# A change to a kernel

A Trainium2 kernel in raw Bass. Each change is traced through the code before it is run; then its result is given, and at the end why.

## The inputs

From the reference program:

~~~python
kernel_name = 'mk_prb_d1_jaxref_r8_5b882e'
~~~

The reference program's inputs, by name, type and shape:

~~~text
L0_attn_x: float32 [16, 256, 128]
L0_attn_Wq: float32 [128, 128]
L0_attn_bq: float32 [128]
L0_attn_Wk: float32 [128, 128]
L0_attn_bk: float32 [128]
L0_attn_Wv: float32 [128, 128]
L0_attn_bv: float32 [128]
L0_attn_Wo: float32 [128, 128]
L0_attn_bo: float32 [128]
L0_attn_phase_modulators: float32 [16, 16]
L0_attn_interference_weights: float32 [16]
L0_ffn_gate_w: float32 [8, 128]
L0_ffn_w1: float32 [8, 128, 512]
L0_ffn_b1: float32 [8, 512]
L0_ffn_w2: float32 [8, 512, 128]
L0_ffn_b2: float32 [8, 128]
~~~

## The kernel

This version passes the check below. Parts that the changes do not touch are left out, as marked.

~~~python
import numpy as np
import concourse.bass as bass
from concourse import mybir
from contextlib import ExitStack
def attention_and_experts(nc, x, Wq, bq, Wk, bk, Wv, bv, Wo, bo, phase, weights, gate_w, w1, b1, w2, b2, out):
    f32, bf16, i32 = mybir.dt.float32, mybir.dt.bfloat16, mybir.dt.int32
    ALU, ACT, AX = mybir.AluOpType, mybir.ActivationFunctionType, mybir.AxisListType
    ds = bass.ds
    BATCH, SEQ, D = x.shape
    W, H = phase.shape
    HD = D // H
    E, _, DFF = w1.shape
    P = 128
    TOK = BATCH * SEQ
    TILES = TOK // P
    QT = SEQ // P
    SIDES = 2
    SIDE_B = BATCH // SIDES
    SIDE_TILES = TILES // SIDES
    SIDE_TOK = TOK // SIDES
    UNITS = SIDES * H
    BLK = QT * SEQ
    COLS = SIDE_B * BLK
    BANK = 512
# ... lines 25 to 28 left out
    SCALE = 1.0 / np.sqrt(HD)
# ... lines 30 to 32 left out
    PROD = PARTS * PARTS * HD
    MAXROW = 96
    STACK = MAXROW + PARTS
    VC = 32
    OC = HD + 1
    SLOTS = VC // OC
    LEAD = (SLOTS - 1) * OC
    GR = 4
    OTW = (BANK // P) * GR
# ... lines 42 to 50 left out
    TB = BANK // P
    NQ = TOK // BANK
    NQ_SIDE = NQ // SIDES
    CHUNKS = 4
    CH = TILES // CHUNKS
    WH = W // 2
# ... lines 57 to 59 left out
    with ctx:
        def sb(name, shape, dt=f32):
            return ctx.enter_context(nc.sbuf_tensor(name, shape, dt))
        def sem(name):
            return ctx.enter_context(nc.semaphore(name))
        ident = sb("ident", [P, P])
# ... lines 66 to 68 left out
        one_col = sb("one_col", [P, 1])
        order8, ebase = sb("order8", [P, E]), sb("ebase", [P, E])
        token_row = sb("token_row", [P, TILES])
# ... lines 72 to 76 left out
        iw_s = sb("iw_s", [P, W])
        cw = sb("cw", [P, UNITS * W])
        base = sb("base", [P, TILES, D])
        xnT = sb("xnT", [P, TOK])
        heads = xnT
        region = sb("region", [P, TOK])
        xn = region[:, :].rearrange("p (t d) -> p t d", d=D)
        Vall = sb("Vall", [P, UNITS * SIDE_TILES * HD])
# ... lines 85 to 87 left out
        PARTW = PARTS * BANK // 2
# ... lines 89 to 91 left out
        rest = [work[:, 2 * PARTW + i * BANK:2 * PARTW + (i + 1) * BANK] for i in range(2)]
# ... lines 93 to 99 left out
        lg = sb("lg", [P, 6, TILES * E])
        maskb = sb("maskb", [P, TILES * E], bf16)
        r = sb("r", [P, 10, TILES])
        idx_scatter, idx_gather = sb("idx_scatter", [P, TILES], i32), sb("idx_gather", [P, TILES], i32)
        Qs = [sb(f"Qs{i}", [P, SIDE_TOK], bf16) for i in range(2)]
        Ks = [sb(f"Ks{i}", [P, SIDE_TOK], bf16) for i in range(2)]
# ... lines 106 to 118 stand in the diff
        nm_rows = sb("nm_rows", [PARTS * SIDE_TILES, P], bf16)
        flag = sb("flag", [1, 1], i32)
# ... lines 121 to 126 stand in the diff
        small_in, const_ready = sem("small_in"), sem("const_ready")
        SMALL = 8 * 16
        def over(a, n):
            return a.unsqueeze(2).to_broadcast([P, a.shape[1], n])
        def load_stack(sp, u, par, c0=0, n=SIDE_TOK, done=None):
            rows = parts_dram[:, :, :, :, :].rearrange("k s f i c -> k (s f) i c")
            q, k = (rows[kind, ds(u * HD, HD), :, ds(c0, n)] for kind in range(2))
            (d_step, _), (i_step, _), (c_step, _) = k.ap
            to = slice(0, n) if done else slice(c0, c0 + n)
            sp.dma_start(Ks[par][0:PROD, to], bass.AP(k.tensor, k.offset, [[0, PARTS], [i_step, HD * PARTS], [c_step, n]])
                         ).then_inc(done or stack_in[par], 16)
            for i in range(PARTS):
                qi = q[:, i, :]
                sp.dma_start(Qs[par][i * PARTS * HD:(i + 1) * PARTS * HD, to],
                             bass.AP(qi.tensor, qi.offset, [[d_step, HD], [0, PARTS], [c_step, n]])).then_inc(done or stack_in[par], 16)
        def store_parts(sp, m):
            n, kind = m // 2, m % 2
            col = (n % NQ_SIDE) * BANK
            src = part0[m] if n < NQ_SIDE else part[m % 2]
            sp.dma_start(parts_dram[kind, n // NQ_SIDE, :, :, col:col + BANK], src).then_inc(parts_out[m // 4 if n < NQ_SIDE else m % 2], 16)
        def v_to_tiles(n, bank):
            side, ts = n // NQ_SIDE, (n % NQ_SIDE) * TB
            size = H * SIDE_TILES * HD
            dst = Vall[:, side * size:(side + 1) * size].rearrange("p (h t d) -> p t h d", h=H, d=HD)
            return nc.vector.tensor_tensor(dst[:, ts:ts + TB, :, :], bank[:, :].rearrange("p (t h d) -> p t h d", h=H, d=HD),
                                           bv_s[:, :].rearrange("p (h d) -> p h d", d=HD).unsqueeze(1).to_broadcast([P, TB, H, HD]), ALU.add)
        setup = ExitStack()
        with setup:
# ... lines 155 to 161 left out
            phase_s = scratch(W * H)
            ph = scratch(4 * W * H).rearrange("p (a b) -> p a b", a=4)
            stats = scratch(6 * TILES).rearrange("p (t s) -> p t s", s=6)
# ... lines 165 to 181 left out
            with nc.Block() as block:
                @block.sync
                def _(sp):
                    xv = x.rearrange("b (t p) d -> p (b t) d", p=P)
                    for c in range(CHUNKS):
                        sp.dma_start(base[:, c * CH:(c + 1) * CH, :], xv[:, c * CH:(c + 1) * CH, :]).then_inc(x_in[c], 16)
                        if c == 0:
                            for dst, src in ((wq_s, Wq), (wk_s, Wk)):
                                sp.dma_start(dst[:, :], src).then_inc(wqk_in, 16)
                    sp.dma_start(phase_s, phase.rearrange("w h -> (w h)").partition_broadcast(P)).then_inc(small_in, 16)
                    sp.dma_start(brow[:, 0:D], bq.rearrange("(a d) -> a d", a=1)).then_inc(small_in, 16)
                    sp.dma_start(brow[:, D:2 * D], bk.rearrange("(a d) -> a d", a=1)).then_inc(small_in, 16)
                    sp.dma_start(iw_s[:, :], weights.partition_broadcast(P)).then_inc(small_in, 16)
# ... lines 195 to 198 left out
                    for dst, src in ((wv_s, Wv), (wo_s, Wo)):
                        sp.dma_start(dst[:, :], src).then_inc(w_in, 16)
# ... lines 201 to 215 left out
                def _(pool):
                    pool.memset(one_col[:, :], 1.0).then_inc(root_table, 1)
                    pool.memset(zeros, 0.0).then_inc(const_ready, 1)
                    pool.memset(ident[:, :], 0.0).then_inc(pool_const, 1)
# ... lines 220 to 230 left out
                    for i in range(2):
                        pool.memset(Vst_blocks[i][:, :, HD:OC], 1.0).then_inc(pool_const, 1)
# ... lines 233 to 249 left out
                    nc.gpsimd.tensor_tensor(wsq[:, 0:D], wq_s[:, :], wq_s[:, :], ALU.mult).then_inc(w_squared, 1)
                    nc.gpsimd.tensor_tensor(wsq[:, D:2 * D], wk_s[:, :], wk_s[:, :], ALU.mult).then_inc(w_squared, 1)
# ... lines 252 to 269 left out
                def _(act):
                    act.dma_start(bq_s[:, :], bq.rearrange("(d a) -> d a", a=1)).then_inc(bias_in, 16)
                    act.dma_start(bk_s[:, :], bk.rearrange("(d a) -> d a", a=1)).then_inc(bias_in, 16)
                    def root(c, n=1):
                        act.wait_ge(var_ready, c + n)
                        s = slice(c * CH, (c + n) * CH)
                        nc.scalar.activation(ln[:, 1, s], ln[:, 0, s], ACT.Sqrt).then_inc(root_ready, 1)
# ... lines 277 to 279 left out
                    def copy_xT(n):
                        act.wait_ge(xT_made, n + 1)
                        nc.scalar.activation(xnT[:, n * BANK:(n + 1) * BANK], banks[n % 2][:, :], ACT.Copy).then_inc(xT_copied, 1)
# ... lines 283 to 308 left out
                def _(dve):
# ... lines 310 to 319 left out
                    def moments(c):
# ... lines 321 to 324 left out
                        nc.vector.tensor_scalar(ln[:, 0, s], mv[:, s, 1], EPS, None, ALU.add).then_inc(var_ready, 1)
                    def inverse_root(c, n=1):
# ... lines 327 to 330 left out
                        link(nc.vector.scalar_tensor_tensor(ln[:, 4, s], ln[:, 3, s], -0.5, ln[:, 0, s], ALU.mult, ALU.mult))
                        nc.vector.scalar_tensor_tensor(ln[:, 5, s], ln[:, 4, s], 1.5, ln[:, 2, s], ALU.add, ALU.mult).then_inc(rstd_ready, 1)
                    def normalise(c):
                        inverse_root(c)
                        dve.wait_ge(rstd_ready, c + 1)
                        for t in range(c * CH, (c + 1) * CH):
                            nc.vector.tensor_scalar(xn[:, t, :], base[:, t, :], mv[:, t, 0:1], ln[:, 5, t:t + 1],
                                                    ALU.subtract, ALU.mult).then_inc(xn_ready, 1)
# ... lines 339 to 344 left out
                    def rest_of(m):
# ... lines 346 to 348 left out
                        nc.vector.scalar_tensor_tensor(rest[m % 2], banks[2 + m % 4][:, :], (bq_s, bk_s)[m % 2][:, :],
                                                       part0[m][:, 0, :], ALU.add, ALU.subtract).then_inc(rest1, 1)
# ... lines 351 to 367 left out
                    link(nc.vector.scalar_tensor_tensor(bound[:, 2 * D:4 * D], brow, -1.0, brow, ALU.mult, ALU.max))
                    link(nc.vector.tensor_tensor(brow, bound[:, 0:2 * D], bound[:, 2 * D:4 * D], ALU.add))
                    link(nc.vector.reduce_max(one[:, 0:2], brow.rearrange("a (k p) -> a k p", p=D), AX.X))
                    link(nc.vector.tensor_tensor(one[:, 2:3], one[:, 0:1], one[:, 1:2], ALU.mult))
                    link(nc.vector.tensor_scalar(one[:, 3:4], one[:, 2:3], SCALE * HD, S_PLAIN, ALU.mult, ALU.is_lt))
                    link(nc.vector.tensor_copy(flag[:, :], one[:, 3:4]))
                @block.tensor
                def _(pe):
                    def turn_x(n):
# ... lines 377 to 379 left out
                        for i in range(TB):
                            ins = nc.tensor.transpose(banks[n % 2][:, i * P:(i + 1) * P], xn[:, n * TB + i, :], ident[:, :])
# ... lines 382 to 385 left out
                    for n in range(NQ_SIDE):
                        pe.wait_ge(xT_copied, n + 1)
                        for kind, w in enumerate((wq_s, wk_s)):
# ... lines 389 to 391 left out
                            nc.tensor.matmul(banks[2 + m % 4][:, :], w[:, :], xnT[:, n * BANK:(n + 1) * BANK],
# ... lines 393 to 396 left out
                    nc.tensor.matmul(banks[6][0:1, 0:2 * D], one_col[:, :], wsq, start=True, stop=True).then_inc(norms_made, 1)
# ... lines 398 to 405 left out
                    nc.tensor.transpose(banks[0][:, 0:E * FCH], gb_rows[:, 0, :], ident[0:E * FCH, 0:E * FCH])
                    nc.tensor.transpose(banks[0][:, E * FCH:E * FCH + E], gb_rows[0:E, 1, :], ident[0:E, 0:E]).then_inc(gb_turned, 1)
        att = ExitStack()
        with att:
            def asem(name):
                return att.enter_context(nc.semaphore(name))
            rows_in = [asem(f"rows_in{i}") for i in range(2)]
# ... lines 413 to 422 stand in the diff
                "route", "gate_in", "gate_exp", "mask_ready", "index_ready"))
            scattered, pool_comb, base_ready = asem("scattered"), asem("pool_comb"), asem("base_ready")
            gathered = [asem(f"gathered{c}") for c in range(CHUNKS)]
            fc_in = [asem(f"fc_in{i}") for i in range(2)]
            fc_out, stored0 = asem("fc_out"), asem("stored0")
            LOGITS = NQ_SIDE
# ... lines 429 to 433 left out
            def pool_side1(pool):
                for t in range(SIDE_TILES, TILES):
                    nc.gpsimd.tensor_scalar(xn[:, t, :], base[:, t, :], mv[:, t, 0:1], ln[:, 5, t:t + 1],
                                            ALU.subtract, ALU.mult).then_inc(xn1_ready, 1)
            def pe_side1(pe, w):
                if w < W // 2:
# ... lines 440 to 445 left out
                    for q in range(TB):
                        ins = nc.tensor.transpose(x_bank[c % 2][:, q * P:(q + 1) * P], xn[:, (NQ_SIDE + c) * TB + q, :], ident[:, :])
                    ins.then_inc(x_made, 1)
                else:
                    if w == W // 2:
                        pe.wait_ge(x_read, LOGITS)
                    share = TILES // (W // 2)
# ... lines 453 to 456 left out
            def dve_side1(dve, w):
                if w < W // 2 and w % 2 == 0:
# ... lines 459 to 461 left out
                    nc.vector.tensor_copy(xnT[:, n * BANK:(n + 1) * BANK], x_bank[c % 2][:, :]).then_inc(x_read, 1)
            def pe_qkv(pe, par, w):
                c4, phase_ = w // (W // 4), w % 4
                if phase_ == 0:
# ... lines 466 to 469 left out
                    nc.tensor.matmul(x_bank[i % 2][:, :], (wq_s, wk_s)[j % 2][:, :], xnT[:, n * BANK:(n + 1) * BANK],
# ... lines 471 to 479 left out
            def dve_qkv(dve, par, w):
# ... lines 481 to 484 left out
                if phase_ == 0:
                    dve.wait_ge(x_made, i + 1)
                    dve.wait_ge(parts_out[j % 2], 16 * (NQ_SIDE + j // 2))
                    nc.vector.tensor_scalar(p_[:, 0, :], x_bank[i % 2][:, :], (bq_s, bk_s)[j % 2][:, :], None, ALU.add).then_inc(part_step, 1)
                    dve.wait_ge(part_step, 2 * j + 1)
                    nc.vector.scalar_tensor_tensor(r_, x_bank[i % 2][:, :], (bq_s, bk_s)[j % 2][:, :], p_[:, 0, :],
                                                   ALU.add, ALU.subtract).then_inc(x_read, 1)
# ... lines 492 to 507 left out
            def pe_routing(pe, w):
                if w == 6:
                    pe.wait_ge(mask_ready, 1)
                    pe.wait_ge(x_read, C0)
                    for i, before in enumerate((below_b, ones_b)):
                        nc.tensor.matmul(x_bank[i][:, 0:TILES * E], before[:, :], maskb[:, :], start=True, stop=True).then_inc(x_made, 1)
            def dve_routing(dve, w):
# ... lines 515 to 521 left out
                if w == 0:
                    dve.wait_ge(x_made, C0)
                    nc.vector.tensor_copy(lg[:, 5, :], x_bank[LOGITS % 2][:, 0:TILES * E]).then_inc(x_read, 1)
                if w == 4:
                    dve.wait_ge(x_read, C0)
                    link(nc.vector.reduce_max(r[:, 0, :], g[5], AX.X))
                    nc.vector.tensor_tensor(g[0], g[5], over(r[:, 0, :], E), ALU.subtract).then_inc(gate_in, 1)
# ... lines 529 to 534 left out
                if w == 6:
# ... lines 536 to 539 left out
                    nc.vector.tensor_copy(lg[:, 0, E:TILES * E], x_bank[1][:, 0:(TILES - 1) * E]).then_inc(x_read, 2)
# ... lines 541 to 561 left out
                if w == 15:
# ... lines 563 to 565 left out
                    nc.vector.tensor_tensor(r[:, 0, :], r[:, 3, :], r[:, 6, :], ALU.mult).then_inc(index_ready, 1)
            links = {4: 2, 5: 2, 6: 2, 7: 2, 8: 2, 9: 2, 10: 2, 11: 2, 12: 3, 13: 4, 14: 5, 15: 1}
            ROUTED = [sum(links.get(v, 0) for v in range(w)) for w in range(W)]
            def act_gate(act):
                act.wait_ge(gate_in, 1)
                nc.scalar.activation(lg[:, 1, :], lg[:, 0, :], ACT.Exp).then_inc(gate_exp, 1)
            HALF_CH = CH // 2
            def pool_scatter(pool, c, after=None):
                if c == 0:
                    pool.wait_ge(index_ready, 3)
                for t in range(c * HALF_CH, (c + 1) * HALF_CH):
                    if after is not None:
                        pool.wait_ge(exp_done, after + 2 * (t % HALF_CH))
                    pool.indirect_dma_start(out=slots_dram, out_offset=bass.IndirectOffsetOnAxis(
                        ap=idx_scatter[:, t:t + 1], axis=0), in_=xn[:, t, :], in_offset=None).then_inc(scattered, 16)
            def sp_expert_in(sp, e, par):
                sp.dma_start(e_x[par], slots_dram[ds(e * CAP, CAP), :].rearrange("(t p) d -> p t d", p=P)).then_inc(fc_in[par], 16)
                w1_rows = w1.rearrange("e d f -> (e d) f")
                w2_rows = w2.rearrange("e f d -> (e f) d")
                sp.dma_start(e_w1[par], w1_rows[ds(e * D, D), :]).then_inc(fc_in[par], 16)
                sp.dma_start(e_w2[par], w2_rows[ds(e * DFF, DFF), :].rearrange("(f p) d -> p f d", p=P)).then_inc(fc_in[par], 16)
                sp.dma_start(e_b2[par][:, :], b2.rearrange("e d -> (e d)")[ds(e * D, D)].partition_broadcast(P)).then_inc(fc_in[par], 16)
            def sp_expert_out(sp, e):
                sp.wait_ge(x_read, (e + 1) * EI + X0)
                sp.dma_start(expert_dram[ds(e * CAP, CAP), :].rearrange("(t p) d -> p t d", p=P), e_o).then_inc(fc_out, 16)
            def pe_expert(pe, e, pair_e, par, w):
# ... lines 592 to 600 left out
                elif w < 2 + 2 * FCH:
                    f, half = (w - 2) // 2, (w - 2) % 2
# ... lines 603 to 613 left out
            def dve_expert(dve, e, par, w):
# ... lines 615 to 621 left out
                elif w < 2 + 2 * FCH:
                    f, half = (w - 2) // 2, (w - 2) % 2
# ... lines 624 to 632 left out
            def pool_gather(pool, c, after=None):
                if c == 0:
                    pool.wait_ge(fc_out, 16 * (E + 1))
                for t in range(c * HALF_CH, (c + 1) * HALF_CH):
                    if after is not None:
                        pool.wait_ge(exp_done, after + 2 * (t % HALF_CH))
# ... lines 639 to 641 left out
            def pool_combine(pool, c):
                s = slice(c * CH, (c + 1) * CH)
                nc.gpsimd.tensor_tensor(base[:, s, :], base[:, s, :], bo_s[:, :].unsqueeze(1).to_broadcast([P, CH, D]),
                                        ALU.add).then_inc(pool_comb, 1)
                pool.wait_ge(gathered[c], 16 * CH)
                nc.gpsimd.tensor_tensor(got[:, s, :], got[:, s, :], over(r[:, 0, s], D), ALU.mult).then_inc(pool_comb, 1)
                pool.wait_ge(pool_comb, 2 * (c + 1))
                nc.gpsimd.tensor_tensor(base[:, s, :], base[:, s, :], got[:, s, :], ALU.add).then_inc(base_ready, 1)
            hv = heads[:, :].rearrange("p (t f) -> p t f", f=D)
            hT0 = region[:, 0:BANK]
            OUT_STEPS = W // 2
            def pe_output(pe, n, w):
                i = XO + 2 * n
                if w == 0:
                    pe.wait_ge(x_read, i)
                    for q in range(TB):
                        ins = nc.tensor.transpose(x_bank[0][:, q * P:(q + 1) * P], hv[:, n * TB + q, :], ident[:, :])
# ... lines 659 to 664 left out
            def dve_output(dve, n, w):
# ... lines 666 to 670 left out
                if w == 2:
                    dve.wait_ge(x_made, i + 2)
                    b = base[:, n * TB:(n + 1) * TB, :]
                    nc.vector.tensor_tensor(b, b, x_bank[1][:, :].rearrange("p (t d) -> p t d", d=D), ALU.add).then_inc(x_read, 1)
# ... lines 675 to 680 left out
            def load_rows(sp, u, par):
                sp.wait_ge(nm_copied, u + 2)
                for i in range(PARTS):
                    sp.dma_start(Qs[par][MAXROW + i:MAXROW + i + 1, :].rearrange("a (t c) -> a t c", c=P),
                                 nm_rows[i * SIDE_TILES:(i + 1) * SIDE_TILES, :]).then_inc(rows_in[par], 16)
# ... lines 686 to 692 left out
            def pe_scores(pe, no, par, p, rr):
                pe.wait_ge(sc_read, no + p + 1)
                for qt in range(QT):
                    ins = nc.tensor.matmul(sc_bank[rr][:, qt * SEQ:(qt + 1) * SEQ], Qs[par][0:PROD, ds(p * SEQ + qt * P, P)],
                                           Ks[par][0:PROD, ds(p * SEQ, SEQ)], start=True, stop=True)
                ins.then_inc(sc_made, 1)
            def dve_scores(dve, no, par, p, rr):
                dve.wait_ge(sc_made, no + p + 1)
                nc.vector.reduce_max(negmax[par][:, ds(p * QT, QT)], sc_bank[rr][:, :].rearrange("p (t k) -> p t k", k=SEQ),
# ... lines 702 to 705 left out
            def transposed_products(par, p, rr):
                for kt in range(QT):
                    ins = nc.tensor.matmul(sc_bank[rr][:, kt * SEQ:(kt + 1) * SEQ], Ks[par][0:STACK, ds(p * SEQ + kt * P, P)],
                                           Qs[par][0:STACK, ds(p * SEQ, SEQ)], start=True, stop=True)
                ins.then_inc(sc_made, 1)
            def dve_transposed(dve, no, par, p, rr):
                dve.wait_ge(sc_made, no + p + 1)
                nc.vector.tensor_copy(T[par][:, ds(p * BANK, BANK)], sc_bank[rr][:, :]).then_inc(sc_read, 1)
            def dve_split(dve, no, u, par):
                n = SIDE_TILES
                dve.wait_ge(sc_read, no + SIDE_B + 2)
                dve.wait_ge(nm_turned, u + 1)
                nc.vector.tensor_copy(nm_parts[:, 0:n], negmax[par][:, :]).then_inc(split, 1)
                dve.wait_ge(split, 4 * u + 1)
                nc.vector.tensor_tensor(nm_rest[:, :], negmax[par][:, :], nm_parts[:, 0:n], ALU.subtract).then_inc(split, 1)
                dve.wait_ge(split, 4 * u + 2)
                nc.vector.tensor_copy(nm_parts[:, n:2 * n], nm_rest[:, :]).then_inc(split, 1)
                dve.wait_ge(split, 4 * u + 3)
                nc.vector.tensor_tensor(nm_parts[:, 2 * n:3 * n], nm_rest[:, :], nm_parts[:, n:2 * n], ALU.subtract).then_inc(split, 1)
            def pe_turn_max(pe, u):
                pe.wait_ge(split, 4 * u + 4)
                pe.wait_ge(nm_copied, u + 1)
                nc.tensor.transpose(bank_b[:, 0:P], nm_parts[:, :], identb[:, :]).then_inc(nm_turned, 1)
            def dve_turn_max(dve, pair, par):
                u = 2 * pair + par
                if not (isinstance(pair, int) and u == 0):
                    dve.wait_ge(rows_in[1 - par], ROWS * (pair + par))
                dve.wait_ge(nm_turned, u + 2)
                nc.vector.tensor_copy(nm_rows[:, :], bank_b[0:PARTS * SIDE_TILES, 0:P]).then_inc(nm_copied, 1)
            def pe_products(pe, u, par, w, rr):
                q = GROUP_OF[w]
                slot, bank = w - FIRST_OF[q], pv_bank[q % 2]
                opens, closes = slot == 0, w == LAST_OF[q]
                pe.wait_ge(v_staged, u + 1)
                pe.wait_ge(exp_done, u * W + w + 1)
                if opens:
                    pe.wait_ge(pv_copied, u * GROUPS + q + 1)
                for half in range(2):
                    for kt in range(QT):
                        for j in range(GR):
                            blk = (2 * j + half) * QT + kt
                            at = LEAD + blk * VC - slot * OC
                            ins = nc.tensor.matmul(bank[VC * j:VC * (j + 1), half * SEQ:(half + 1) * SEQ], Vst[par][:, at:at + VC],
                                                   Pr[rr][:, blk * SEQ:(blk + 1) * SEQ], start=opens and half == 0 and kt == 0,
                                                   stop=closes and half == 1 and kt == QT - 1)
                ins.then_inc(pv_done, 1)
            def dve_products(dve, u, q):
                dve.wait_ge(pv_done, u * W + LAST_OF[q] + 1 + 2)
                dve.wait_ge(turned, u * GROUPS + q + 1)
# ... lines 755 to 806 stand in the diff
            FIRST_OF = (0, 3, 6, 8, 11, 14)
            LAST_OF = (2, 5, 7, 10, 13, 15)
# ... lines 809 to 819 stand in the diff
                for phase, w0, w1_ in (PHASES0 if first else PHASES):
                    for w in range(w0, w1_):
                        step(phase, w, w - w0, w % 2)
                        if w == WH:
                            after(None)
                    after(phase)
            FIRST, SECOND, PLAIN, EXPERT, FINAL = range(5)
            KINDS = ([FIRST, SECOND] + [PLAIN] * (EPAIR - 2) + [EXPERT] * (E // 2)
                     + [PLAIN] * (LAST - EPAIR - E // 2) + [FINAL])
            def units(unit):
                for pair, kind in enumerate(KINDS):
                    for par in range(2):
                        unit(pair, par, kind)
            def plain_tensor(pe):
                pe.sem_inc(pv_done, 2)
                pe.sem_inc(turned, 2)
                pe.sem_inc(nm_turned, 1)
                for u in range(2):
                    pe.wait_ge(stack_in[u], LOADS * (2 - u))
                    for p in range(SIDE_B):
                        if u == 1 and p == EARLY:
                            pe.wait_ge(rows_in[0], ROWS)
                            for q in range(SIDE_B):
                                if q % 2 == 0 and q:
                                    pe.wait_ge(t0_copied, q // 2)
                                else:
                                    pe.wait_ge(sc_read, T0_NO + q // 2 + q % 2 + 1)
                                transposed_products(0, q, q % 2)
                        pe_scores(pe, 2 * SIDE_B if u and p >= EARLY else SIDE_B * u, u, p, p % 2)
                    pe_turn_max(pe, u)
                def unit(pair, par, kind):
                    u = 2 * pair + par
                    two, one = kind != FINAL, kind != FINAL or par == 0
# ... lines 853 to 858 stand in the diff
                                pe_scores(pe, pair_no(u, 0), par, k * A_PAIRS + c, c % 2)
                        if phase == B and one:
                            pe.wait_ge(rows_in[1 - par], ROWS * (pair + 1 + par))
                            pe_transposed(pe, pair_no(u, 1, two), 1 - par, k, rr)
                        if kind == FIRST:
                            (pe_side1, pe_routing)[par](pe, w)
                        elif kind == SECOND:
                            pe_qkv(pe, par, w)
                        elif kind == EXPERT:
                            pe_expert(pe, u - EU, pair - EPAIR, par, w)
                        elif kind == FINAL:
# ... lines 870 to 884 stand in the diff
                        if u == 1 and p == EARLY:
                            for q in range(1, SIDE_B, 2):
                                dve_transposed(dve, T0_NO, 0, q, q % 2)
                            dve.wait_ge(t0_copied, SIDE_B // 2)
                            dve.sem_inc(sc_read, SIDE_B // 2)
                        dve_scores(dve, 2 * SIDE_B if u and p >= EARLY else SIDE_B * u, u, p, p % 2)
                    dve_split(dve, 2 * SIDE_B * u, u, u)
                    dve_turn_max(dve, 0, u)
                def unit(pair, par, kind):
                    u = 2 * pair + par
                    two, one = kind != FINAL, kind != FINAL or par == 0
                    first = kind == FIRST and par == 0
# ... lines 897 to 902 stand in the diff
                        if phase == B and one:
                            dve.wait_ge(exp_done, W * u + 1)
                            dve_transposed(dve, pair_no(u, 1, two), 1 - par, k, rr)
                        if kind == FIRST:
                            (dve_side1, dve_routing)[par](dve, w)
                        elif kind == SECOND:
                            dve_qkv(dve, par, w)
                        elif kind == EXPERT:
                            dve_expert(dve, u - EU, par, w)
                        elif kind == FINAL:
# ... lines 913 to 934 stand in the diff
                def unit(pair, par, kind):
                    u = 2 * pair + par
                    if kind == FIRST and par == 0:
                        act.wait_ge(sc_read, T0_NO + SIDE_B + 2)
                    elif kind == FINAL and par == 1:
                        act.wait_ge(sc_read, pair_no(u, 0) - SIDE_B + 2)
                    for half in range(2):
                        if half == 0:
                            if kind == FIRST and par == 1:
                                act.wait_ge(sc_read, pair_no(0, 1) + SIDE_B + 2)
                            elif kind != FIRST and not (kind == FINAL and par == 1):
                                act.wait_ge(sc_read, pair_no(u, 0) + 2)
                        for w in range(half * WH, (half + 1) * WH):
                            act_step(act, u * W + w, par, w % 2)
                        if kind == FIRST and par == 1 and half == 0:
# ... lines 950 to 964 stand in the diff
                            pool_scatter(pool, c, paced)
                        c = 2 * (u - CU) + half
                        if 0 <= c < 2 * CHUNKS:
                            pool_gather(pool, c, paced)
# ... lines 969 to 985 stand in the diff
                    load_rows(sp, u, u)
                def unit(u, par, e=None, next_expert=False):
                    sp.wait_ge(sc_made, pair_no(u, 0))
                    load_stack(sp, u + 2, par)
                    if e is not None:
                        sp_expert_out(sp, e)
                    if next_expert:
                        sp_expert_in(sp, e + 2, 1 - par)
                    load_rows(sp, u + 2, par)
# ... lines 995 to 1007 left out
                for u in range(4, EU):
                    unit(u, u % 2)
                sp.wait_ge(scattered, 16 * TILES)
# ... lines 1011 to 1015 left out
                for e in range(E):
                    unit(EU + 1 + e, (e + 1) % 2, e, next_expert=e + 2 < E)
                for u in range(EU + E + 1, 2 * LAST):
                    unit(u, u % 2)
                sp_output(sp)
                for i in range(2):
                    sp.wait_ge(rows_in[i], ROWS * UNITS // 2)
                    sp.wait_ge(stack_in[i], LOADS * (UNITS // 2 + 1 - i))
# ... lines 1024 to 1028 left out
            g_in, g_start, g_scores, g_angle, g_sine, g_exp, g_sum, g_chain, g_turned, g_copied, g_out, g_done = (asem(n) for n in (
# ... lines 1030 to 1032 left out
            def general_tiles(eng, tile):
                with eng.Fori(0, UNITS) as u:
                    with eng.Fori(0, SIDE_B) as b:
                        tile(u, b, (u * SIDE_B + b) * QT)
            def general_sync(sp):
# ... lines 1038 to 1043 left out
                sp.wait_ge(g_in, LOADS * UNITS * SIDE_B)
            def general_tensor(pe):
                pe.sem_inc(g_scores, QT)
                def tile(u, b, n0):
                    for qt in range(QT):
# ... lines 1049 to 1054 left out
                        for kt in range(QT):
                            ins = nc.tensor.transpose(banks[1][:, kt * P:(kt + 1) * P], g_acc[:, kt * P:(kt + 1) * P], ident[:, :])
                        ins.then_inc(g_turned, 1)
                        pe.wait_ge(g_copied, n + 1)
                        for kt in range(QT):
                            ins = nc.tensor.matmul(banks[2][:, 0:HD], g_accT[:, kt * P:(kt + 1) * P],
                                                   Vall[:, ds(u * SIDE_TILES * HD + (b * QT + kt) * HD, HD)], start=kt == 0, stop=kt == QT - 1)
                        ins.then_inc(g_out, 1)
                general_tiles(pe, tile)
            def general_scalar(act):
                def tile(u, b, n0):
                    for qt in range(QT):
                        with act.Fori(0, W) as w:
# ... lines 1068 to 1071 left out
                            nc.scalar.activation(g_p, g_y, ACT.Exp, bias=g_col[:, 0:1], accum_out=g_col[:, 1:2]).then_inc(g_exp, 1)
                general_tiles(act, tile)
            def general_vector(dve):
                dve.sem_inc(g_done, 1)
                def tile(u, b, n0):
                    for qt in range(QT):
# ... lines 1078 to 1081 left out
                        with dve.Fori(0, W) as w:
# ... lines 1083 to 1103 left out
                            nc.vector.scalar_tensor_tensor(g_acc, g_p, g_col[:, 3:4], g_acc, ALU.mult, ALU.add).then_inc(g_sum, 1)
# ... lines 1105 to 1108 left out
                        first = u * HD + (u // H) * (SIDE_TILES - 1) * D + (b * QT + qt) * D
                        nc.vector.tensor_copy(heads[:, ds(first, HD)], banks[2][:, 0:HD]).then_inc(g_done, 1)
# ... lines 1111 to 1121 left out
            def all_general_sync(sp):
                sp_side1(sp, 0, PARTS1)
                sp.wait_ge(scattered, 16 * TILES)
# ... lines 1125 to 1131 left out
            def all_general_tensor(pe):
# ... lines 1133 to 1144 left out
                pe.wait_ge(g_done, UNITS * SIDE_B * QT + 1)
# ... lines 1146 to 1167 left out
            def all_general_gpsimd(pool):
                pool.sem_inc(fc_out, 16)
# ... lines 1170 to 1193 left out
        with fin:
# ... lines 1195 to 1202 left out
            with nc.Block() as block:
# ... lines 1204 to 1232 left out
                def _(dve):
                    for n in range(N):
                        dve.wait_ge(o_made, n + 1)
                        b = base[:, T0 + n * TB:T0 + (n + 1) * TB, :]
                        nc.vector.tensor_tensor(b, b, banks[2 + n % 2][:, :].rearrange("p (t d) -> p t d", d=D), ALU.add).then_inc(o_added, 1)
# ... lines 1238 to 1263 left out
~~~

## The check

Each version is built for the chip and then run in the instruction-level simulator with its race detector on. The run must end, and the outputs must be finite and agree with the reference within bounds. A version can fail by a data race, a semaphore race, a deadlock, NaN or inf, wrong values, a read of memory that it has not written, or a refusal by the build. The simulator fills memory that was never written with NaN and refuses most reads of bytes that still belong to an earlier tile. The race detector takes semaphore waits and drains, with what follows from them, as order. Queue order serves between TensorE's matmuls and transposes, except in the row-tile case below; on another engine it does not order a compute instruction's write after an earlier compute instruction's read, whatever the distance. It also counts as data races, when nothing orders them, two engines on one PSUM bank and 32-partition quadrant, reads included; two matmuls from different row tiles of one tiling mode into one bank and quadrant; and two Pool instructions in which different Q7 cores both read or both write the same 16 partitions, the cores being counted from each operand's start partition. A wait on an engine's compute instruction covers its earlier compute instructions. Most reads of SBUF or PSUM bytes last written under another tensor's name are refused, padding included.

## Change 1, to the kernel above

~~~diff
--- before.py
+++ after.py
@@ -106,13 +106,11 @@
         Vst = [sb(f"Vst{i}", [P, LEAD + SIDE_TILES * VC]) for i in range(2)]
         Vst_blocks = [v[:, LEAD:LEAD + SIDE_TILES * VC].rearrange("p (t c) -> p t c", c=VC) for v in Vst]
         pv_s = [sb(f"pv_s{i}", [P, BANK]) for i in range(2)]
-        OT = [sb(f"OT{i}", [P, WH * OTW * OC]) for i in range(2)]
-        rsum = [sb(f"rsum{i}", [P, WH * OTW]) for i in range(2)]
-        gain = sb("gain", [P, WH * OTW])
-        terms = sb("terms", [P, WH + 1, OTW * HD])
-        flat_terms = terms[:, :, :].rearrange("p w a -> p (w a)")
-        mv = flat_terms[:, 0:2 * TILES].rearrange("p (t s) -> p t s", s=2)
-        ln = flat_terms[:, 2 * TILES:8 * TILES].rearrange("p (a t) -> p a t", a=6)
+        rsum = sb("rsum", [P, SLOTS, OTW])
+        gain = sb("gain", [P, SLOTS, OTW])
+        terms = [sb(f"terms{i}", [P, SLOTS, OTW * HD]) for i in range(2)]
+        mv = sb("mv", [P, TILES, 2])
+        ln = sb("ln", [P, 6, TILES])
         negmax = [sb(f"negmax{i}", [P, SIDE_TILES]) for i in range(2)]
         nm_rest = sb("nm_rest", [P, SIDE_TILES])
         nm_parts = sb("nm_parts", [P, P], bf16)
@@ -121,6 +119,7 @@
         banks = [ctx.enter_context(nc.psum_tensor(f"bank{i}", [P, BANK], f32)) for i in range(7)]
         bank_b = ctx.enter_context(nc.psum_tensor("bank_b", [P, 2 * BANK], bf16))
         pv_bank, tr_bank, sc_bank, x_bank = banks[0:2], banks[2], banks[3:5], banks[5:7]
+        sum_bank = bank_b[:, BANK:BANK + 2 * OTW * HD].bitcast(f32)
         stack_in = [sem(f"stack_in{i}") for i in range(2)]
         LOADS = (1 + PARTS) * 16
         parts_out = [sem(f"parts_out{i}") for i in range(2)]
@@ -413,10 +412,11 @@
             ROWS = PARTS * 16
             sc_made, sc_read = asem("sc_made"), asem("sc_read")
             split, nm_turned, nm_copied = asem("split"), asem("nm_turned"), asem("nm_copied")
-            v_staged, exp_done, pv_done, pv_copied, turned, turned_copied = (asem(n) for n in (
-                "v_staged", "exp_done", "pv_done", "pv_copied", "turned", "turned_copied"))
-            rsum_ready, half_read, summed, pool_step = asem("rsum_ready"), asem("half_read"), asem("summed"), asem("pool_step")
-            last_half, exp_table, t0_copied = asem("last_half"), asem("exp_table"), asem("t0_copied")
+            v_staged, exp_done, pv_done, pv_copied, turned = (asem(n) for n in (
+                "v_staged", "exp_done", "pv_done", "pv_copied", "turned"))
+            inverted, gain_ready, terms_ready, terms_summed, summed = (asem(n) for n in (
+                "inverted", "gain_ready", "terms_ready", "terms_summed", "summed"))
+            exp_table, t0_copied = asem("exp_table"), asem("t0_copied")
             x_made, x_read = asem("x_made"), asem("x_read")
             xn1_ready, part_step, side_parts = asem("xn1_ready"), asem("part_step"), asem("side_parts")
             route, gate_in, gate_exp, mask_ready, index_ready = (asem(n) for n in (
@@ -755,52 +755,41 @@
                 nc.vector.tensor_copy(pv_s[q % 2][:, :], pv_bank[q % 2][:, :]).then_inc(pv_copied, 1)
             def pe_turn(pe, u, q):
                 pe.wait_ge(pv_copied, u * GROUPS + q + 1 + 2)
-                pe.wait_ge(turned_copied, u * GROUPS + q + 1)
+                if u or q:
+                    pe.wait_ge(terms_ready, u * GROUPS + q)
                 for i in range(BANK // P):
                     ins = nc.tensor.transpose(tr_bank[:, i * P:(i + 1) * P], pv_s[q % 2][:, i * P:(i + 1) * P], ident[:, :])
                 ins.then_inc(turned, 1)
             def dve_turned(dve, u, q):
-                half, size = FIRST_OF[q] // WH, LAST_OF[q] - FIRST_OF[q] + 1
-                dve.wait_ge(half_read, 2 * u + half + 1)
-                dve.wait_ge(turned, u * GROUPS + q + 1 + 2)
-                w = FIRST_OF[q] - half * WH
-                dst = OT[half][:, w * OTW * OC:(w + size) * OTW * OC].rearrange("p (s a c) -> p a s c", s=size, c=OC)
-                src = tr_bank[:, :].rearrange("p (a c) -> p a c", c=VC)[:, :, 0:size * OC].rearrange("p a (s c) -> p a s c", c=OC)
-                nc.vector.tensor_copy(dst, src).then_inc(turned_copied, 1)
-            def dve_row_sums(dve, u, half):
-                dve.wait_ge(turned_copied, GROUPS * u + GROUPS // 2 * (half + 1) + 1)
-                row_sums = OT[half][:, :].rearrange("p (a c) -> p a c", c=OC)[:, :, HD:OC]
-                nc.vector.reciprocal(rsum[half][:, :].rearrange("p (a b) -> p a b", b=1), row_sums).then_inc(rsum_ready, 1)
+                n, size = u * GROUPS + q, LAST_OF[q] - FIRST_OF[q] + 1
+                slots = tr_bank[:, :].rearrange("p (a c) -> p a c", c=VC)[:, :, 0:size * OC].rearrange("p a (s c) -> p s a c", c=OC)
+                weight = over(iw_s[:, FIRST_OF[q]:LAST_OF[q] + 1], OTW)
+                dve.wait_ge(turned, n + 1 + 2)
+                nc.vector.reciprocal(rsum[:, 0:size, :].unsqueeze(3), slots[:, :, :, HD:OC]).then_inc(inverted, 1)
+                dve.wait_ge(inverted, n + 1)
+                nc.vector.tensor_tensor(gain[:, 0:size, :], rsum[:, 0:size, :], weight, ALU.mult).then_inc(gain_ready, 1)
+                dve.wait_ge(gain_ready, n + 1)
+                if n >= 2:
+                    dve.wait_ge(terms_summed, n - 1)
+                nc.vector.tensor_tensor(terms[n % 2][:, 0:size, :].rearrange("p s (a d) -> p s a d", d=HD), slots[:, :, :, 0:HD],
+                                        gain[:, 0:size, :].unsqueeze(3).to_broadcast([P, size, OTW, HD]), ALU.mult).then_inc(terms_ready, 1)
+            def pe_sum(pe, u, q):
+                n = u * GROUPS + q
+                pe.wait_ge(terms_ready, n + 1)
+                if q == 0 and u:
+                    pe.wait_ge(summed, u)
+                for w in range(FIRST_OF[q], LAST_OF[q] + 1):
+                    ins = nc.tensor.matmul(sum_bank, ident[:, :], terms[n % 2][:, w - FIRST_OF[q], :], start=w == 0, stop=w == W - 1)
+                ins.then_inc(terms_summed, 1)
+            def dve_heads(dve, u):
+                dve.wait_ge(terms_summed, (u + 1) * GROUPS)
+                at = u * HD + (u // H) * (SIDE_TILES - 1) * D
+                dst = heads[:, ds(at, (SIDE_TILES - 1) * D + HD)]
+                dst = bass.AP(dst.tensor, dst.offset, [dst.ap[0], [D, BANK // P], [GR * D, GR], [1, HD]])
+                nc.vector.tensor_copy(dst, sum_bank.rearrange("p (q j d) -> p q j d", j=GR, d=HD)).then_inc(summed, 1)
             def act_step(act, g, par, rr):
                 act.wait_ge(pv_done, g + 1)
                 nc.scalar.activation(Pr[rr][:, :], T[par][:, :], ACT.Exp, scale=cw[:, ds(g, 1)]).then_inc(exp_done, 1)
-            def sum_half(eng, ops, step, first, u, half):
-                a = WH * OTW
-                eng.wait_ge(rsum_ready, 2 * u + half + 1)
-                ops.tensor_tensor(gain[:, :].rearrange("p (w a) -> p w a", a=OTW), rsum[half][:, :].rearrange("p (w a) -> p w a", a=OTW),
-                                  over(iw_s[:, half * WH:(half + 1) * WH], OTW), ALU.mult).then_inc(step, 1)
-                eng.wait_ge(step, first + 1)
-                o = OT[half][:, :].rearrange("p (a c) -> p a c", c=OC)[:, :, 0:HD]
-                ops.tensor_tensor(terms[:, 0:WH, :].rearrange("p w (a d) -> p (w a) d", d=HD), o, over(gain[:, :], HD),
-                                  ALU.mult).then_inc(half_read, 1)
-                eng.wait_ge(half_read, 2 * u + half + 3)
-                n, k = WH // 2, 1
-                while n > 1:
-                    ops.tensor_tensor(terms[:, 0:n, :], terms[:, 0:n, :], terms[:, n:2 * n, :], ALU.add).then_inc(step, 1)
-                    n, k = n // 2, k + 1
-                    eng.wait_ge(step, first + k)
-                if half == 0:
-                    ops.tensor_tensor(terms[:, WH, :], terms[:, 0, :], terms[:, 1, :], ALU.add).then_inc(step, 1)
-                    return k + 1
-                ops.tensor_tensor(terms[:, 0, :], terms[:, 0, :], terms[:, 1, :], ALU.add).then_inc(step, 1)
-                eng.wait_ge(step, first + k + 1)
-                at = u * HD + (u // H) * (SIDE_TILES - 1) * D
-                dst = heads[:, ds(at, (SIDE_TILES - 1) * D + HD)]
-                dst = bass.AP(dst.tensor, dst.offset, [dst.ap[0], [D, BANK // P], [GR * D, GR], [1, HD]])
-                x_, y_ = (terms[:, i, :].rearrange("p (q j d) -> p q j d", j=GR, d=HD) for i in (0, WH))
-                ops.tensor_tensor(dst, x_, y_, ALU.add).then_inc(summed, 1)
-                return k + 1
-            HALF_STEPS = WH.bit_length()
             def stage_v(pool, u, par):
                 nc.gpsimd.tensor_copy(Vst_blocks[par][:, :, 0:HD], Vall[:, ds(u * SIDE_TILES * HD, SIDE_TILES * HD)]
                                       .rearrange("p (t d) -> p t d", d=HD)).then_inc(v_staged, 1)
@@ -809,11 +798,13 @@
             GROUPS = len(FIRST_OF)
             GROUP_OF = tuple(sum(w > last for last in LAST_OF) for w in range(W))
             TURN_AT = {min(last + 1, W - 1): q for q, last in enumerate(LAST_OF)}
+            SUM_AT = {last + 2: q for q, last in enumerate(LAST_OF) if last + 2 < W}
             A, B, C, D_ = range(4)
             PHASES = ((A, 0, W // 4), (B, W // 4, 3 * W // 4), (C, 3 * W // 4, W))
             PHASES0 = ((D_, 0, 2), (B, 2, 2 + SIDE_B), (A, 2 + SIDE_B, W - 2), (C, W - 2, W))
             A_PAIRS = SIDE_B // (W // 4)
             LAST = UNITS // 2 - 1
+            MAX_AT = 4
             EPAIR = 4
             EU = 2 * EPAIR
             def run_steps(step, after, first):
@@ -853,6 +844,10 @@
                     first = kind == FIRST and par == 0
                     def step(phase, w, k, rr):
                         pe_products(pe, u, par, w, rr)
+                        if w == 0 and u:
+                            pe_sum(pe, u - 1, GROUPS - 1)
+                        if w == 1 and u == 1:
+                            pe_turn_max(pe, 2)
                         if phase == A and two:
                             pe.wait_ge(stack_in[par], LOADS * (pair + 3 - par))
                             for c in range(A_PAIRS):
@@ -870,15 +865,16 @@
                             pe_output(pe, 2 * par + w // OUT_STEPS, w % OUT_STEPS)
                         if w in TURN_AT:
                             pe_turn(pe, u, TURN_AT[w])
-                    def after(phase):
-                        if phase == (C if first else B) and two:
+                        if w == MAX_AT and two and not first:
                             pe_turn_max(pe, u + 2)
-                    run_steps(step, after, first)
+                        if w in SUM_AT:
+                            pe_sum(pe, u, SUM_AT[w])
+                    run_steps(step, lambda phase: None, first)
                 units(unit)
+                pe_sum(pe, UNITS - 1, GROUPS - 1)
             def plain_vector(dve):
                 dve.sem_inc(sc_read, 2)
                 dve.sem_inc(pv_copied, 2)
-                dve.sem_inc(turned_copied, 1)
                 dve.sem_inc(nm_copied, 1)
                 for u in range(2):
                     for p in range(SIDE_B):
@@ -897,6 +893,10 @@
                     def step(phase, w, k, rr):
                         if w in TURN_AT:
                             dve_products(dve, u, TURN_AT[w])
+                        if w == 1 and u:
+                            dve_heads(dve, u - 1)
+                        if w == 2 and u == 1:
+                            dve_turn_max(dve, 1, 0)
                         if phase == A and two:
                             for c in range(A_PAIRS):
                                 dve_scores(dve, pair_no(u, 0), par, k * A_PAIRS + c, c % 2)
@@ -913,22 +913,17 @@
                             dve_output(dve, 2 * par + w // OUT_STEPS, w % OUT_STEPS)
                         if w in TURN_AT:
                             dve_turned(dve, u, TURN_AT[w])
+                        if w == MAX_AT and two and not first:
+                            dve_turn_max(dve, pair + 1, par)
                     def after(phase):
                         if phase == A and two:
                             dve_split(dve, pair_no(u, 0), u + 2, par)
-                        if phase is None:
-                            dve_row_sums(dve, u, 0)
-                        if phase == (C if first else B) and two:
-                            dve_turn_max(dve, pair + 1, par)
-                        if phase == C:
-                            dve_row_sums(dve, u, 1)
                     run_steps(step, after, first)
                 units(unit)
-                dve.wait_ge(pool_step, HALF_STEPS * (2 * UNITS - 1))
-                sum_half(dve, nc.vector, last_half, 0, UNITS - 1, 1)
+                dve_heads(dve, UNITS - 1)
                 dve.wait_ge(summed, UNITS)
             def plain_scalar(act):
-                nc.scalar.activation(gain[:, 0:1], one_col[:, :], ACT.Exp).then_inc(exp_table, 1)
+                nc.scalar.activation(gain[:, 0, 0:1], one_col[:, :], ACT.Exp).then_inc(exp_table, 1)
                 for q in range(0, SIDE_B, 2):
                     act.wait_ge(sc_made, T0_NO + q + 1)
                     nc.scalar.activation(T[0][:, q * BANK:(q + 1) * BANK], sc_bank[0][:, :], ACT.Copy).then_inc(t0_copied, 1)
@@ -950,15 +945,13 @@
                             act_gate(act)
                 units(unit)
             def plain_gpsimd(pool):
-                pool.sem_inc(half_read, 2)
                 pool.wait_ge(exp_table, 1)
                 pool.wait_ge(xn1_ready, SIDE_TILES)
                 pool.sem_inc(fc_out, 16)
                 for u in range(2):
                     stage_v(pool, u, u)
-                def unit(u, par, last=False):
-                    for half in range(1 if last else 2):
-                        sum_half(pool, nc.gpsimd, pool_step, HALF_STEPS * (2 * u + half), u, half)
+                def unit(u):
+                    for half in range(2):
                         paced = u * W + WH * half + 10
                         c = 2 * u + half - 3
                         if 0 <= c < 2 * CHUNKS:
@@ -969,17 +962,13 @@
                             if c % 2:
                                 pool_combine(pool, c // 2)
                 CU = EU + E + 1
-                for u in range(H):
-                    unit(u, u % 2)
+                for u in range(2 * LAST):
+                    unit(u)
                     stage_next(pool, u)
-                for u in range(H, 2 * LAST):
-                    unit(u, u % 2)
-                    stage_v(pool, u + 2, u % 2)
-                unit(UNITS - 2, 0)
-                unit(UNITS - 1, 1, last=True)
             def stage_next(pool, u):
                 if u == H - 2:
                     pool.wait_ge(x_read, X0)
+                pool.wait_ge(pv_done, (u + 1) * W + 2)
                 stage_v(pool, u + 2, u % 2)
             def plain_sync(sp):
                 for u in range(2):
~~~

### Trace

1. The diff, in order.
 - Buffers: `OT`, the paired `rsum`, and the old `gain`/`terms` go. New are `rsum` and `gain` [P, SLOTS, OTW], two `terms` buffers, and separate `mv` and `ln`.
 - PSUM: `sum_bank` is added as a bitcast slice of `bank_b`.
 - Semaphores: `turned_copied`, `rsum_ready`, `half_read`, `pool_step` and `last_half` go. `inverted`, `gain_ready`, `terms_ready` and `terms_summed` arrive, and `summed` stays.
 - Helpers: `pe_turn` waits on `terms_ready`. `dve_turned` does reciprocal, gain and terms. `pe_sum` and `dve_heads` are new, and `sum_half` is removed.
 - Schedule: `SUM_AT` and `MAX_AT = 4` are new. `pe_turn_max` moves to w = 4 (w = 1 when u = 1 for index 2), and `dve_turn_max` moves to w = 4 (w = 2 when u = 1).
 - Pool: it keeps only staging and gather/scatter, and `stage_next` gains a wait on `pv_done`.

2. Sizes. `FIRST_OF` and `LAST_OF` give W = 16 and at most 3 slots, so `VC = 32` with OC = 9 and HD = 8 fits. `v_to_tiles` splits 512 columns into TB = 4 by H·HD = 128, so H = 16 and UNITS = 32. OTW = 4·4 = 16 and OTW·HD = 128. A side holds 16 tiles with QT = 2, so SIDE_B = 8 and A_PAIRS = 2. `sum_bank` is bf16 columns 512..767 of `bank_b`, which is 128 fp32 columns at bytes 1024..1535. `bank_b[:, 0:P]` takes bytes 0..255 of the same 2 KiB bank. SBUF shrinks where `OT` and the large `terms` leave, so no sum is needed.

3. Operands of `pe_sum`: fp32 `ident` and fp32 `terms`, [128, 128] output, inside one bank. Legal. `dve_turned` reads at most one PSUM tensor per instruction and the other inputs are in SBUF, also legal. `dve_heads` copies PSUM to SBUF in 4-D.

4. Does DVE reuse `rsum`, `gain` and `terms` safely? The reciprocal of n writes `rsum`, last read by the gain product of n−1, and `gain_ready` n was waited for. The gain product of n waits `inverted` n+1; that wait covers the earlier terms product of n−1, which read `gain`. Terms of n ≥ 2 wait `terms_summed` n−1, so the sum of n−2, the same buffer, is finished. All three close on printed waits. The ACT dummy write to `gain` precedes the exponentials, which reach DVE through `exp_done`, PE and `turned`.

5. `tr_bank`: `pe_turn` for n waits `terms_ready` ≥ n, so the DVE reads of n−1 are finished. `dve_turned` waits `turned` n+3, with 2 added at the start. Closed.

6. Does a max transpose break the open sum group? The Trainium skill's PSUM page says a bf16 transpose clears the bank's written bits whatever its flag. A group for unit u opens at w = 4 (SUM_AT = {4:0, 7:1, 9:2, 12:3, 15:4}) and closes at w = 0 of unit u+1 by `pe_sum(pe, u - 1, GROUPS - 1)`. `pe_turn_max(pe, u + 2)` at w = 4 stands just before `pe_sum(pe, u, SUM_AT[w])`, and the special one at u = 1, w = 1 follows the closing sum. PE completes matmuls in order, so accumulation itself is intact.

7. Is the bank shared by two engines at once? The accessors of `bank_b` are now PE transposes, PE sums, the DVE copy in `dve_turn_max` and the DVE copy in `dve_heads`. Each PE/DVE pair needs an order, even with different bytes.

8. Unit 1, w = 0 and 1. PE at w = 0 issues `pe_sum(0, 5)`, bringing `terms_summed` to 6. At w = 1 PE runs `pe_products`, then `pe_turn_max(pe, 2)` with waits `split` ≥ 12 and `nm_copied` ≥ 3. DVE at w = 1 runs `dve_heads(0)`, which waits `terms_summed` ≥ 6 and reads `sum_bank` on all partitions. `split` reaches 12 in unit 0 after phase A. `nm_copied` is 1 plus the two preamble copies = 3. Both hold before unit 1.

9. Could another PE wait order `dve_heads(0)` before that transpose? The w = 0 `pe_scores` wait `sc_read` values from DVE score reads no later than w = 0, issued before `dve_heads(0)`. `pe_products` at w = 1 waits `exp_done` and `v_staged`. ACT's printed waits for unit 1 are `pv_done` and the `sc_read` count of unit 0's transposed copies, and the unit's own transposed copies on DVE start only at w = 4. Apart from DVE's last wait, `summed` is waited for only in `pe_sum` with q = 0, at w = 4. So nothing orders the DVE read of bank 7 against the PE transpose into bank 7. They share quadrants, hence a bank conflict. Some `pe_side1` lines are left out, but here `pe_side1` runs only in unit 0, before `dve_heads(0)`, and `pe_routing` acts only at w = 6.

10. Second place, every unit from 1 on with `two`. At w = 4 PE issues `pe_turn_max(u + 2)`, then at once `pe_sum(u, 0)`. For u = 1 the sum waits `terms_ready` ≥ 7 and `summed` ≥ 1. DVE gives the first at w = 3 (TURN_AT[3] = 0) and the second at w = 1. `dve_turn_max(1, 1)` runs on DVE at w = 4, after both, waits `nm_turned` ≥ 5, and copies `bank_b[0:48, 0:P]`. That copy can start as soon as the transpose lands, just when the sum matmuls write the same bank. `nm_copied` is waited for only in the next `pe_turn_max`. No line orders the pair.

11. The contrast at u = 1, w = 2: `dve_turn_max(1, 0)` precedes the DVE work of w = 3 whose `terms_ready` 7 the sum awaits, so that copy is ordered before the sum.

12. Does anything stop the run earlier? At w = 4 DVE runs `dve_split` (after w = 3), then transposed copies, then the max copy. PE needs `split`, `sc_read` and `terms_ready`, all issued before it in DVE order. Its `rows_in` threshold equals what `pe_transposed` waits for at the same step. No cycle is visible. Final `pe_sum(UNITS - 1, 5)` and `dve_heads(UNITS - 1)` match at 192.

13. Pool: `stage_v(u+2)` waits `pv_done` ≥ 16(u+1)+2, so unit u's reads of `Vst[par]` are over. `dve_heads` writes side-0 columns of `xnT` in the first 16 units, and setup's PE reads of those columns precede them.

14. Weighing: accumulation, reuse and progress hold, but sharing bank 7 leaves two unordered PE/DVE pairs. The first met should be `dve_heads(0)` against `pe_turn_max(2)`, followed by `dve_turn_max(1, 1)` against `pe_sum(1, 0)`. Both lack order on every schedule, so the race detector is expected to report a data race on the PSUM bank.

Verdict before the run: it fails with a data race (chance of passing: 4 in 100).

### Result

The version failed with a data race.

~~~text
PsumBankConflict: PSUM bank conflict (core 0): PE WRITE(bank_b) and the earlier DVE READ(bank_b) both use PSUM bank 7, partitions 0-31, and nothing orders them: the earlier instruction is DVE instruction #204 and engine PE is only synchronized with DVE instructions through #200.
Prior Instruction I-16636 : DVE TensorCopy wait:S[terms_summed]>=6 out=[dt.float32@xnT_set:[[4096, 128], [128, 4], [512, 4], [1, 8]]] in=[dt.float32@bank_b_set+256:[[512, 128], [1, 128]]]  update:S[summed]++1
Current Instruction I-1635 :  PE Matmult wait:S[nm_copied]>=3 out=[dt.bfloat16@bank_b_set:[[1024, 128], [1, 128]]] in=[dt.bfloat16@identb_set:[[128, 128], [1, 128]], dt.bfloat16@nm_parts_set:[[128, 128], [1, 128]]] start_tensor_calc=True stop_tensor_calc=True is_transpose=True tile_size=(128, 128) tile_position=(0, 0)  update:S[nm_turned]++1
~~~

## Trying a fix

Steps 8 and 9 found it: DVE #204 is `dve_heads(0)`, PE's write is `pe_turn_max(pe, 2)`, and PE knows DVE only through #200. The transpose needs `summed` ≥ 1. Step 10's pair needs `nm_copied` ≥ u + 4 before `pe_sum(u, 0)`.

~~~diff
--- before.py
+++ after.py
@@ -848,4 +848,5 @@
                             pe_sum(pe, u - 1, GROUPS - 1)
                         if w == 1 and u == 1:
+                            pe.wait_ge(summed, 1)
                             pe_turn_max(pe, 2)
                         if phase == A and two:
@@ -868,4 +869,5 @@
                         if w == MAX_AT and two and not first:
                             pe_turn_max(pe, u + 2)
+                            pe.wait_ge(nm_copied, u + 4)
                         if w in SUM_AT:
                             pe_sum(pe, u, SUM_AT[w])
~~~

`summed` 1 comes from `dve_heads(0)` itself, which needs only sums issued at w = 0. `nm_copied` starts at 1, so the copy of index u + 2 brings it to u + 4; that copy's `rows_in` threshold was already met by PE. Later max transposes follow `dve_heads` through `split`. The new risk is a cycle through left-out DVE steps, or a race that Pool's removed waits used to prevent; both seem less likely than a pass. Chance of passing: 82 in 100.

The patched version passed the check.

The pass bears out the cause: both pairs now have an order, and neither wait closes a cycle; each hunk was not tested alone, and the patched version was not run on a chip. The forecast's "only sums issued at w = 0" is false: five of the six groups that `terms_summed` counts are issued in unit 0. The patch cures the fault and keeps the change, giving up the overlap of the max copy with the sums.

## Why change 1 failed

What decides is the bank × quadrant rule, given in the check's text and the Trainium skill's PSUM page: two engines that access one bank and quadrant need an order, even when their bytes are disjoint. Before the change, the printed attention code used `bank_b` just for the max transposes and their copies, ordered by `nm_turned` and `nm_copied`. By that page a chip is harmed too when the two accesses overlap: `PSUM_COLLISION` is raised and the read mostly returns wrong data (not run).

The trace in hindsight. The prediction of a data race was right, and steps 8 and 9 decided it. Step 9 used `sc_read` counts through `pair_no`, whose definition is left out; "only synchronized with DVE instructions through #200" confirms its conclusion. Step 10's second pair, `dve_turn_max(1, 1)` against `pe_sum(1, 0)`, was not reached by the first run. The patched version orders it: at u = 1 its wait asks `nm_copied` for 5, which is 1 plus the four copies 0 to 3. Its pass also answers step 12's doubt about a cycle, in the simulator, for a schedule with more waits. Three lists in the trace are too short, without harm to the forecast. Step 1's list for Pool leaves out `pool_combine`, which stays. Step 9's list of ACT's waits in unit 1 leaves out `gate_in`, for which `act_gate` waits only after w = 7. Step 10 says that `nm_copied` is waited for only in the next `pe_turn_max`, but `load_rows` on SP waits for it too; PE meets the `rows_in` of those rows only in the next unit, so the pair stays unordered.

To carry over. When a change places a new accumulator in free columns of a PSUM bank already in use, pair the engines' accesses to that bank that share a 32-partition quadrant, whatever their columns, old ones and reads included, and find an order by semaphore waits or drains, direct or through other engines, for every cross-engine pair, particularly in units with a special schedule such as w = 1 of unit 1.
